# A change to a kernel

A Trainium2 kernel in raw Bass. Each change is traced through the code before it is run; then its result is given, and at the end why.

## The inputs

From the reference program:

~~~python
kernel_name = 'mk_gnn_preln_d1_gnn_r8_d8cb73'
_drawn_inputs = setup_inputs
def setup_inputs(seed: int=0):
    np.random.seed(seed)
    _w = jnp.asarray
    def _rec_inputs():
        import jax
        import jax.numpy as jnp
        _gk = jax.random.key(seed)
        x = -0.0001006 + 1 * jax.random.normal(jax.random.fold_in(_gk, 1), (12500, 48), jnp.float32)
        src = jax.random.randint(jax.random.fold_in(_gk, 2), (400000,), 0, 12500, jnp.int32)
        dst = jnp.minimum((12500 * jax.random.uniform(jax.random.fold_in(_gk, 3), (400000,)) ** 2.0).astype(jnp.int32), 99999)
        _o = jnp.argsort(dst, stable=True)
        src = src[_o]
        dst = dst[_o]
        edge_attr_32 = 0.000189758 + 1.00013 * jax.random.normal(jax.random.fold_in(_gk, 11), (400000, 32), jnp.float32)
        return (x, src, dst, edge_attr_32)
    x, src, dst, edge_attr_32 = _rec_inputs()
    def _L0_gnn_setup():
        import jax, jax.numpy as jnp
        import numpy as np
        N_NODES = 12500
        key = jax.random.key(seed)
        k1, k2, k3, k4, k5, k6 = jax.random.split(key, 6)
        node_dim, edge_dim, hidden = (48, 32, 128)
        E = 200000
        x = jax.random.normal(k1, (N_NODES, node_dim), dtype=jnp.float32)
        edge_index = jax.random.randint(k2, (2, E), 0, N_NODES, dtype=jnp.int64)
        edge_attr = jax.random.normal(k3, (E, edge_dim), dtype=jnp.float32)
        in_dim = 2 * node_dim + edge_dim
        s1 = 1.0 / np.sqrt(in_dim)
        s2 = 1.0 / np.sqrt(hidden)
        W1 = jax.random.uniform(k4, (in_dim, hidden), minval=-s1, maxval=s1, dtype=jnp.float32)
        b1 = jax.random.uniform(k5, (hidden,), minval=-s1, maxval=s1, dtype=jnp.float32)
        W2 = jax.random.uniform(k6, (hidden, node_dim), minval=-s2, maxval=s2, dtype=jnp.float32)
        b2 = jnp.zeros((node_dim,), dtype=jnp.float32)
        return {'x': x, 'edge_index': edge_index, 'edge_attr': edge_attr, 'W1': W1, 'b1': b1, 'W2': W2, 'b2': b2}
    _L0_gnn_all = _L0_gnn_setup()
    _L0_gnn_in = {k: v for k, v in _L0_gnn_all.items() if k in ('W1', 'b1', 'W2', 'b2')}
    del _L0_gnn_all
    return {'x': x, 'src': src, 'dst': dst, 'edge_attr_32': edge_attr_32, 'L0_gnn_W1': _L0_gnn_in['W1'], 'L0_gnn_b1': _L0_gnn_in['b1'], 'L0_gnn_W2': _L0_gnn_in['W2'], 'L0_gnn_b2': _L0_gnn_in['b2']}
def setup_inputs(seed=0):
    import zlib
    import numpy as np
    out = dict(_drawn_inputs(seed))
    spreads = {'L0_gnn_b2': (0.0, 0.1)}
    factors = {}
    for name, (base, spread) in spreads.items():
        noise = np.random.default_rng([zlib.crc32(name.encode()), seed]).standard_normal(out[name].shape)
        drawn = base * np.exp(spread * noise) if base else spread * noise
        out[name] = jnp.asarray(drawn.astype(out[name].dtype))
    for name, factor in factors.items():
        out[name] = (out[name] * factor).astype(out[name].dtype)
    return out
~~~

## The kernel

This version passes the check below. Parts that the changes do not touch are left out, as marked.

~~~python
from contextlib import ExitStack
import concourse.bass as bass
from concourse import mybir
F32 = mybir.dt.float32
I32 = mybir.dt.int32
F32R = mybir.dt.float32r
ALU = mybir.AluOpType
ACT = mybir.ActivationFunctionType
AX = mybir.AxisListType
ds = bass.ds
P = 128
BANK = 512
TILES = 4
SLOTS = 4
WIN = 48
# ... lines 16 to 18 left out
BLOCKS = 9
# ... lines 20 to 27 left out
EARLY = 16
EARLY_A = 32
EARLY_B = 8
# ... lines 31 to 43 left out
def gnn(nc, x_rows, x_main, x_last, x_t, src_t, src_p, dst_t, dst_n, edge_t, w1, b1, w2, b2, out_t):
    feat, n_nodes = x_t.shape
# ... lines 46 to 55 left out
    early_tiles = EARLY * TILES
    p_cols = items * e_cols // P
    span = BLOCKS * P
# ... lines 59 to 65 left out
    chunk_tiles, units = 14, 7
    chunks = node_tiles // chunk_tiles
    e_row = 64
    k_rows = e_row + edge_feat
    h_rows = 2 * feat + 1
    late = 16
    late_groups = late + 2
    front = n_nodes * 95 // 100
    pieces = 5
    front_piece = front // pieces
    gen_cols, gen_k = 500, 5
    rounds = n_nodes // (gen_cols * gen_k)
    assert hidden == P and 0 < last < P and feat == WIN and k_rows <= P
    assert chunks * chunk_tiles == node_tiles and chunk_tiles == 2 * units
    assert n_tiles == ALL_TILES and cycles > EARLY + 5
    assert BLOCKS * PARTS >= node_tiles and RUN_PARTS[0] * words <= BANK and runs == PERIOD
    assert PERIOD == 2 * SLOTS and LEAD == SLOTS and early_tiles == EARLY_A + EARLY_B + EARLY_C
    assert rounds * gen_cols * gen_k == n_nodes and front_piece * pieces == front
    a_table = nc.dram_tensor("a_table", [padded, hidden], F32).ap()
    b_table = nc.dram_tensor("b_table", [padded, hidden], F32).ap()
    dst_row = nc.dram_tensor("dst_row", [P, n_tiles], F32).ap()
    key_row = nc.dram_tensor("key_row", [P, p_cols], F32).ap()
    base_row = nc.dram_tensor("base_row", [1, groups], F32).ap()
    ctx = ExitStack()
    with ctx:
        def sb(name, shape, dt=F32):
            return ctx.enter_context(nc.sbuf_tensor(name, shape, dt))
        def sem(name):
            return ctx.enter_context(nc.semaphore(name))
        nodes = sb("nodes", [P, padded])
        src_sb = sb("src_sb", [P, n_tiles], I32)
        dst_sb = sb("dst_sb", [P, n_tiles], I32)
        dst_rel = sb("dst_rel", [P, n_tiles])
        gath = sb("gath", [P, SLOTS, TILES, hidden])
        lhs = sb("lhs", [k_rows, SLOTS, e_cols])
        rhs = sb("rhs", [k_rows, SLOTS, hidden])
        onehot = sb("onehot", [P, SLOTS, TILES, WIN])
        deg = sb("deg", [WIN, SLOTS])
        b2_deg = sb("b2_deg", [e_row + WIN, 2, feat])
        pair_ident = sb("pair_ident", [e_row + WIN, 2 * WIN])
        sums = sb("sums", [P, 2 * WIN])
        sums_p = sb("sums_p", [P, WIN])
        idx = sb("idx", [P, SLOTS, TILES], I32)
        work = sb("work", [P, node_tiles * feat])
        h_tab = sb("h_tab", [P, BLOCKS * PARTS, words], F32R)
        early_c = sb("early_c", [P, EARLY_C, feat])
        early_stat = sb("early_stat", [P, 5, early_tiles])
        p_hot_sb = sb("p_hot", [P, 2 * chunk_tiles * 2 * feat], F32R)
        early_now = sb("early_now", [P, TILES, feat])
        p_h = sb("p_h", [P, TILES, feat])
        rhs_p = sb("rhs_p", [P, hidden])
        p_b2_deg = sb("p_b2_deg", [P, feat])
        p_deg = sb("p_deg", [P, 1])
        key_sb = sb("key_sb", [P, 3, p_cols])
        key_iota = sb("key_iota", [P, BLOCKS])
        part_from = sb("part_from", [P, PARTS + 1])
        sq_sb = sb("sq_sb", [P, 16, feat])
        stat = sb("stat", [P, 5, chunk_tiles])
        ident_r = sb("ident_r", [P, P], F32R)
        h_t = sb("h_t", [h_rows, HT_SLOTS, 2 * P], F32R)
        w_raw = sb("w_raw", [h_rows, 2, hidden])
        w_ab = sb("w_ab", [h_rows, 2, 2, hidden], F32R)
        w2_sb = sb("w2_sb", [hidden, feat])
        b2_bc = sb("b2_bc", [P, feat])
        ident = sb("ident", [P, P])
        ones_col = sb("ones_col", [P, 1])
        iota_gen = sb("iota_gen", [P, gen_cols])
        iota_part = sb("iota_part", [P, 1])
        base_f = sb("base_f", [1, groups])
        base_i = sb("base_i", [1, groups], I32)
        covered = sb("covered", [P, 1])
        counted = sb("counted", [P, COUNT_PIECES])
        flag = sb("flag", [1, 1], I32)
        late_min = sb("late_min", [1, 2])
        settled = sb("settled", [1, 1], I32)
        gen_idx = sb("gen_idx", [P, 2], I32)
        gen_dst = sb("gen_dst", [P, 2])
        gen_rel = sb("gen_rel", [P, gen_k])
        gen_off = sb("gen_off", [P, gen_k])
        gen_msg = sb("gen_msg", [P, feat])
        out_sb = nodes[0:feat, 0:n_nodes]
        half_stage = chunk_tiles * 2 * hidden
        ab_stage = nodes[:, 0:2 * half_stage].rearrange("p (b j t h) -> p b j t h", b=2, j=chunk_tiles, t=2)
        win_at = 2 * half_stage
        dst_bc = nodes[e_row:e_row + WIN, win_at:win_at + SLOTS * e_cols].rearrange("p (s c) -> p s c", s=SLOTS)
        first_node = nodes[e_row:e_row + WIN, win_at + SLOTS * e_cols:win_at + SLOTS * e_cols + groups]
        bc_at = win_at + SLOTS * e_cols + groups
        base_bc = nodes[:, bc_at:bc_at + groups]
        early_at = bc_at + groups
        early_a = nodes[:, early_at:early_at + EARLY_A * feat].rearrange("p (t f) -> p t f", f=feat)
        gath_cols = gath[:].rearrange("p s t h -> p (s t h)")
        early_b = gath_cols[:, SLOTS * e_cols - EARLY_B * feat:SLOTS * e_cols].rearrange("p (t f) -> p t f", f=feat)
        assert EARLY_B * feat <= e_cols
        pack_low = (key_sb[:, 0:2, :].rearrange("p a c -> p (a c)")[:, 0:chunk_tiles * whole],
                    onehot[:].rearrange("p s t w -> p (s t w)")[:, 0:chunk_tiles * whole])
        spread_i = sq_sb[:].rearrange("p t f -> p (t f)")[:, 0:chunk_tiles * whole].rearrange(
            "p (j w) -> p j w", w=whole).bitcast(I32)
        h_pair = p_hot_sb[:].rearrange("p (b j f) -> p b j f", b=2, j=chunk_tiles)
        early_h = dst_sb[:, 0:early_tiles * feat].bitcast(F32).rearrange("p (t f) -> p t f", f=feat)
        early_parts = ((early_b, 0, EARLY_B), (early_a[:, 0:16, :], EARLY_B, 16), (early_a[:, 16:32, :], EARLY_B + 16, 16),
                       (early_c[:, 0:12, :], EARLY_B + EARLY_A, 12), (early_c[:, 12:24, :], EARLY_B + EARLY_A + 12, 12))
        held = EARLY_B + EARLY_A + 12
        p_dst_bc = nodes[e_row:e_row + WIN, 0:e_cols]
        dst_nat = dst_rel[:]
        gen_oh = h_tab[:].rearrange("p q f -> p (q f)")[:, 0:gen_k * gen_cols].rearrange("p (k c) -> p k c", k=gen_k)
        x_sb = work[:].rearrange("p (j f) -> p j f", f=feat)
        x_sb_i = x_sb.bitcast(I32)
        at = 0
        def part(cols):
            nonlocal at
            at += cols
            assert at <= node_tiles * feat
            return work[:, at - cols:at]
        p_hot = p_hot_sb[:, 0:2 * BLOCKS * P].rearrange("p (b i e) -> p b i e", b=2, i=BLOCKS)
        p_key = part(e_cols)
        assert e_cols <= chunk_tiles * feat
        p_sel = part(2 * PARTS * words).rearrange("p (b w j) -> p b w j", b=2, j=PARTS)
        p_words = part(TILES * words).rearrange("p (t w) -> p t w", t=TILES)
        p_words_i = p_words.bitcast(I32)
        p_low = part(TILES * whole).rearrange("p (t w) -> p t w", t=TILES).bitcast(I32)
        p_bits = part(TILES * whole).rearrange("p (t w) -> p t w", t=TILES).bitcast(I32)
        p_h_i = p_h[:].bitcast(I32)
        p_above = part((PARTS + 1) * TILES).rearrange("p (j t) -> p j t", t=TILES)
        p_mask = part(PARTS * TILES).rearrange("p (j t) -> p j t", t=TILES)
        p_lhs = part(e_cols)
        p_r = part(e_cols).rearrange("p (t h) -> p t h", t=TILES)
        p_onehot = part(TILES * WIN).rearrange("p (t w) -> p t w", t=TILES)
        inside = sq_sb[:].rearrange("p t f -> p (t f)").rearrange("p (b c) -> p b c", b=2)
        gen_z = gath[:, 0, 0, :]
        gen_b = gath[:, 1, 0, :]
        gen_a = gath[:, 2, 0, :]
        gen_zt = gath[:, 3, 0, :]
        ps = ctx.enter_context(nc.psum_tensor("ps", [P, 8, BANK], F32))
        ps_ab = ps[:, 0:4, :].rearrange("p s (j w) -> p s j w", j=2)
        ps_ht = ps[0:2 * feat, 4:6, 0:2 * P]
        ps_z = ps[:, 0:2, :]
        ps_sum = ps[:, 2, 0:2 * WIN]
        ps_out = ps[0:feat, 3, 0:2 * WIN]
        ps_sum_p = ps[:, 2, 2 * WIN:3 * WIN]
        ps_out_p = ps[0:feat, 3, 2 * WIN:3 * WIN]
# ... lines 206 to 211 stand in the diff
        store_of = [k for k, (u0, u1) in enumerate(stores) for _ in range(u0, u1)]
        x_first, x_second, x_rest = sem("x_first"), sem("x_second"), sem("x_rest")
        x_tail, xt_in, pads_zero = sem("x_tail"), sem("xt_in"), sem("pads_zero")
        w_in, we_in, w2_in = sem("w_in"), sem("we_in"), sem("w2_in")
        dst_in, dst_nat_in, src_in = sem("dst_in"), sem("dst_nat_in"), sem("src_in")
        dst_float, dst_row_stored = sem("dst_float"), sem("dst_row_stored")
        tail_zero, ident_zero, ident_ready = sem("tail_zero"), sem("ident_zero"), sem("ident_ready")
        ones_ready, iota_ready, iota_copied = sem("ones_ready"), sem("iota_ready"), sem("iota_copied")
        base_step, base_ready, base_stored, base_spread = sem("base_step"), sem("base_ready"), sem("base_stored"), sem("base_spread")
        rel_ready, pair_zero, pair_ready = sem("rel_ready"), sem("pair_zero"), sem("pair_ready")
        first_ready, inside_step = sem("first_ready"), sem("inside_step")
        cov_summed, flag_ready = sem("cov_summed"), sem("flag_ready")
        settled_step, settled_ready = sem("settled_step"), sem("settled_ready")
        stat_step, var_ready, std_ready, rstd_ready = sem("stat_step"), sem("var_ready"), sem("std_ready"), sem("rstd_ready")
        h_ready, h_turned, ht_ready = sem("h_ready"), sem("h_turned"), sem("ht_ready")
        prod_ready, ab_ready = sem("prod_ready"), sem("ab_ready")
        b_stored = [[sem(f"b_stored{k}_{b}") for b in range(2)] for k in range(len(stores))]
        a_stored = [[sem(f"a_stored{k}_{b}") for b in range(2)] for k in range(len(stores))]
        idx_ready, hot_ready, hott_ready = sem("idx_ready"), sem("hot_ready"), sem("hott_ready")
        gathered = [sem(f"gathered{u}") for u in range(SLOTS)]
        loaded = [sem(f"loaded{u}") for u in range(SLOTS)]
        dst_loaded = [sem(f"dst_loaded{u}") for u in range(SLOTS)]
        z_ready, z_added, r_ready = sem("z_ready"), sem("z_added"), sem("r_ready")
        summed, sums_copied, b2_ready = sem("summed"), sem("sums_copied"), sem("b2_ready")
        folded, out_added = sem("folded"), sem("out_added")
        out_stored = sem("out_stored")
        g_idx_in, g_e_in, g_gathered = sem("g_idx_in"), sem("g_e_in"), sem("g_gathered")
        g_z, g_step, g_r, g_turned, g_rt = sem("g_z"), sem("g_step"), sem("g_r"), sem("g_turned"), sem("g_rt")
        g_prod, g_msg, g_hot, g_sum, g_acc = sem("g_prod"), sem("g_msg"), sem("g_hot"), sem("g_sum"), sem("g_acc")
        key_step, key_stored = sem("key_step"), sem("key_stored")
        hi_ready, lo_ready, wide_zero, w_hi_ready, w_lo_ready = sem("hi_ready"), sem("lo_ready"), sem("wide_zero"), sem("w_hi_ready"), sem("w_lo_ready")
        p_key_in, p_loaded, p_dst_in = sem("p_key_in"), sem("p_loaded"), sem("p_dst_in")
        p_hot_ready, p_run_done, p_above_ready, p_mask_ready = sem("p_hot_ready"), sem("p_run_done"), sem("p_above_ready"), sem("p_mask_ready")
        p_picked, p_h_ready, p_turned, p_lhs_ready = sem("p_picked"), sem("p_h_ready"), sem("p_turned"), sem("p_lhs_ready")
        p_dst_hot, p_dst_hot_t, p_z_ready, p_r_ready = sem("p_dst_hot"), sem("p_dst_hot_t"), sem("p_z_ready"), sem("p_r_ready")
        p_b2_ready, p_summed, p_copied = sem("p_b2_ready"), sem("p_summed"), sem("p_copied")
        p_folded, p_out_added = sem("p_folded"), sem("p_out_added")
        early_in, early_step, early_var = sem("early_in"), sem("early_step"), sem("early_var")
        early_rows = [sem(f"early_rows{q}") for q in range(5)]
        early_std, early_rstd, early_ready = sem("early_std"), sem("early_rstd"), sem("early_ready")
        early_kept = sem("early_kept")
        pack_step, packed, words_kept = sem("pack_step"), sem("packed"), sem("words_kept")
        ident_copied = sem("ident_copied")
        unpack_step, p_unpacked = sem("unpack_step"), sem("p_unpacked")
# ... lines 256 to 258 left out
        dst_flat = dst_row.rearrange("p t -> (p t)").unsqueeze(0)
        key_flat = key_row.rearrange("p t -> (p t)").unsqueeze(0)
# ... lines 261 to 270 left out
        def tile_of(k, it):
            if k < LEAD:
                return early_tiles + within(k)
            k -= LEAD
            c = min(k // PERIOD, cycles - 1)
            return early_tiles + LEAD_TILES + c * CYCLE_TILES + within(k - c * PERIOD) + it * CYCLE_TILES
        def p_tile(c, it):
            return early_tiles + LEAD_TILES + GATHER_TILES + (c + it) * CYCLE_TILES
        kinds = 8
        def by_kind(rows):
            a, b = early_tiles, early_tiles + LEAD_TILES
# ... lines 282 to 309 left out
        def _(sp):
            sp.dma_start(x_sb[:, 0:chunk_tiles, :], x_main[:, 0:chunk_tiles, :]).then_inc(x_first, 16)
            sp.dma_start(x_sb[:, chunk_tiles:2 * chunk_tiles, :], x_main[:, chunk_tiles:2 * chunk_tiles, :]
                         ).then_inc(x_second, 16)
            sp.dma_start(x_sb[:, 2 * chunk_tiles:full, :], x_main[:, 2 * chunk_tiles:full, :]).then_inc(x_rest, 16)
# ... lines 315 to 323 left out
            sp.dma_start(src_sb[:, early_tiles:n_tiles], src_t[:, early_tiles:n_tiles]).then_inc(src_in, 16)
# ... lines 325 to 345 left out
            for c in range(chunks):
# ... lines 347 to 354 left out
                for k, (u0, u1) in enumerate(stores):
                    sp.wait_ge(ab_ready, c * units + u1)
                    j0, j1 = c * chunk_tiles + 2 * u0, c * chunk_tiles + 2 * u1
# ... lines 358 to 377 left out
            def store_front(k):
                part = slice(k * front_piece, (k + 1) * front_piece)
# ... lines 380 to 384 left out
                with sp.If(front_settled > 0):
                    sp.dma_start(out_t[:, part], out_sb[:, part]).then_inc(out_stored, 16)
# ... lines 387 to 452 left out
            with sp.If(front_settled < 1):
                for k in range(pieces):
                    part = slice(k * front_piece, (k + 1) * front_piece)
                    sp.dma_start(out_t[:, part], out_sb[:, part]).then_inc(out_stored, 16)
# ... lines 457 to 460 left out
        def _(pool):
# ... lines 462 to 471 left out
            nc.gpsimd.iota(key_iota[:], [[P, BLOCKS]], base=0, channel_multiplier=1,
# ... lines 473 to 476 left out
            for q, (rows, first, count) in enumerate(early_parts):
                for t in range(count):
# ... lines 479 to 518 left out
        def _(act):
            def root(c):
                act.wait_ge(var_ready, c + 1)
                nc.scalar.activation(stat[:, 3, :], stat[:, 2, :], ACT.Sqrt).then_inc(std_ready, 1)
            def keep_hi(c):
# ... lines 524 to 526 left out
                nc.scalar.copy(h_pair[:, c % 2, :, 0:feat], x_sb[:, c * chunk_tiles:(c + 1) * chunk_tiles, :]).then_inc(hi_ready, 1)
            def keep_words(c):
                part = slice(c * chunk_tiles, (c + 1) * chunk_tiles)
                act.wait_ge(packed, c + 1)
                nc.scalar.copy(h_tab[:, part, 0:feat], x_sb[:, part, :])
                nc.scalar.copy(h_tab[:, part, feat:words], pack_low[c % 2].rearrange("p (j w) -> p j w", w=whole)
# ... lines 533 to 545 left out
            act.dma_start(src_sb[:, 0:early_tiles], src_t[:, 0:early_tiles]).then_inc(early_in, 16)
# ... lines 547 to 634 left out
            def cycle(c, it, first=False, final=False):
                for j in range(PERIOD + EXTRA if final else PERIOD):
# ... lines 637 to 658 left out
                    if first and j == 5:
                        act.wait_ge(early_var, 5)
                        nc.scalar.activation(early_stat[:, 3, held:early_tiles], early_stat[:, 2, held:early_tiles], ACT.Sqrt
                                             ).then_inc(early_std, 1)
                    if c == 1 and j == 5:
                        act.wait_ge(early_ready, 4)
                    if j == 5 and c < EARLY:
                        keep_early(c, it)
                    if j == 6 and not first:
                        rectify_tail(place_p(c - 1, it))
            keep_words(3)
            keep_words(4)
            act.wait_ge(early_var, 4)
            nc.scalar.activation(early_stat[:, 3, 0:held], early_stat[:, 2, 0:held], ACT.Sqrt).then_inc(early_std, 1)
            keep_words(5)
            keep_words(6)
            weigh_b2(0, 0)
            rectify(0, 0)
            act.wait_ge(early_ready, 2)
            act.dma_start(out_sb[:, bc_at:n_nodes], x_t[:, bc_at:n_nodes]).then_inc(xt_in, 16)
            cycle(0, 0, first=True)
            cycle(1, 0)
            with act.Fori(0, EARLY - 2) as it:
                cycle(2, it)
            cycle(EARLY, 0)
            cycle(EARLY + 1, 0)
            with act.Fori(0, cycles - 3 - EARLY) as it:
                cycle(EARLY + 2, it)
            cycle(cycles - 1, 0, final=True)
            for k in range(fetched, fetched + 3):
                weigh_b2(k - 3, 0)
                rectify(k - 3, 0)
                if k % 2 == 0:
                    copy_sums(k - 3, 0)
                if k == fetched:
                    copy_sums_tail(place_p(items - 1, 0))
            act.wait_ge(flag_ready, 1)
            outside = act.value_load(flag[0:1, 0:1], min_val=0, max_val=n_edges)
            with act.If(outside > 0):
                with act.Fori(0, true_tiles) as t:
                    act.wait_ge(g_step, 6 * t + 6)
                    nc.scalar.activation(gen_z, gen_z, ACT.Relu).then_inc(g_r, 1)
                    act.wait_ge(g_turned, t + 1)
                    nc.scalar.copy(gen_zt, ps[:, 1, 0:P]).then_inc(g_rt, 1)
            with act.Else():
                act.nop()
        @block.vector
# ... lines 706 to 717 stand in the diff
                nc.vector.tensor_tensor(sq, xc, xc, ALU.mult).then_inc(stat_step, 1)
                dve.wait_ge(stat_step, 4 * c + 3)
                nc.vector.tensor_reduce(stat[:, 1, :], sq, AX.X, ALU.add).then_inc(stat_step, 1)
                dve.wait_ge(stat_step, 4 * c + 4)
                nc.vector.tensor_scalar(stat[:, 2, :], stat[:, 1, :], 1.0 / feat, EPS, ALU.mult, ALU.add
                                        ).then_inc(var_ready, 1)
                if aside is not None:
                    aside()
# ... lines 726 to 737 stand in the diff
                nc.vector.tensor_tensor(h_pair[:, c % 2, :, feat:2 * feat], x_sb[:, c * chunk_tiles:(c + 1) * chunk_tiles, :],
                                        h_pair[:, c % 2, :, 0:feat].bitcast(F32), ALU.subtract).then_inc(lo_ready, 1)
            def pack_words(c):
                h, low = x_sb_i[:, c * chunk_tiles:(c + 1) * chunk_tiles, :], (1 << LOW_BITS) - 1
                words_i = pack_low[c % 2].rearrange("p (j w) -> p j w", w=whole).bitcast(I32)
                done, n = 5 * c, feat - whole
                if c >= 2:
                    dve.wait_ge(words_kept, c - 1)
                if c:
                    dve.wait_ge(packed, c)
                dve.wait_ge(h_ready, c + 1)
                nc.vector.tensor_scalar(words_i, h[:, :, 0:whole], low, WORD_SHIFT, ALU.bitwise_and,
                                        ALU.logical_shift_left).then_inc(pack_step, 1)
                for q in range(2):
                    field = ((1 << SPLIT_BITS) - 1) << SPLIT_BITS * q
                    nc.vector.tensor_scalar(spread_i[:, :, n * q:n * (q + 1)], h[:, :, whole:feat], field,
                                            FIELD_SHIFT + 2 - SPLIT_BITS * q, ALU.bitwise_and, ALU.logical_shift_left
                                            ).then_inc(pack_step, 1)
                dve.wait_ge(pack_step, done + 3)
                nc.vector.tensor_scalar(spread_i, spread_i, 2, FIELD_MARK, ALU.arith_shift_right, ALU.bitwise_xor
                                        ).then_inc(pack_step, 1)
                dve.wait_ge(hi_ready, c + 1)
                dve.wait_ge(lo_ready, c + 1)
                nc.vector.tensor_scalar(h, h, -(1 << LOW_BITS), None, ALU.bitwise_and).then_inc(pack_step, 1)
                dve.wait_ge(pack_step, done + 5)
                nc.vector.tensor_tensor(words_i, spread_i, words_i, ALU.bitwise_or).then_inc(packed, 1)
# ... lines 764 to 775 stand in the diff
                dve.wait_ge(early_step, 4 * q + 3)
                nc.vector.tensor_reduce(early_stat[:, 1, part], sq, AX.X, ALU.add).then_inc(early_step, 1)
                dve.wait_ge(early_step, 4 * q + 4)
                nc.vector.tensor_scalar(early_stat[:, 2, part], early_stat[:, 1, part], 1.0 / feat, EPS, ALU.mult, ALU.add
                                        ).then_inc(early_var, 1)
            nc.vector.memset(w_raw[:], 0.0).then_inc(pads_zero, 1)
            nc.vector.memset(h_t[2 * feat:h_rows, :, :].bitcast(F32), 1.0).then_inc(pads_zero, 1)
            nc.vector.memset(lhs[0:e_row, :, :], 0.0).then_inc(ones_ready, 1)
            dve.wait_ge(x_first, 16)
            stats(0)
            write_h(0)
            dve.wait_ge(w_hi_ready, 1)
            nc.vector.tensor_tensor(w_ab[:, 1, :, :], w_raw[:], w_ab[:, 0, :, :].bitcast(F32), ALU.subtract
                                    ).then_inc(w_lo_ready, 1)
            dve.wait_ge(x_second, 16)
            def set_pair():
                nc.vector.memset(rhs[0:e_row, :, :], 0.0).then_inc(ones_ready, 1)
                nc.vector.memset(b2_deg[:], 0.0).then_inc(pair_zero, 1)
                nc.vector.memset(pair_ident[:], 0.0).then_inc(pair_zero, 1)
                dve.wait_ge(ident_ready, 1)
                dve.wait_ge(pair_zero, 2)
                nc.vector.tensor_copy(pair_ident[0:WIN, 0:WIN], ident[0:WIN, 0:WIN]).then_inc(pair_ready, 1)
                nc.vector.tensor_copy(pair_ident[e_row:e_row + WIN, WIN:2 * WIN],
                                      ident[e_row:e_row + WIN, e_row:e_row + WIN]).then_inc(pair_ready, 1)
                nc.vector.memset(h_tab[:, node_tiles:BLOCKS * PARTS, :].bitcast(F32), 0.0).then_inc(wide_zero, 1)
            stats(1, 0, set_pair)
            write_h(1)
            dve.wait_ge(x_rest, 16)
            dve.wait_ge(x_tail, 16)
            def find_bases():
                dve.wait_ge(dst_in, 16)
                for tiles, bases in zip(by_kind(dst_sb[0:1, :]), bases_by_kind(base_f[:])):
                    nc.vector.tensor_scalar(bases, tiles[..., 0], float(n_nodes - WIN), None, ALU.min).then_inc(base_step, 1)
                dve.wait_ge(base_step, kinds)
                nc.vector.tensor_copy(base_i[:], base_f[:]).then_inc(base_ready, 1)
            def float_dst():
                dve.wait_ge(dst_nat_in, 16)
                nc.vector.tensor_copy(dst_nat, dst_nat.bitcast(I32)).then_inc(dst_float, 1)
            def split_keys():
                dve.wait_ge(src_in, 32)
                src_f, part_f, key_f = key_sb[:, 0, :].bitcast(I32), key_sb[:, 1, :], key_sb[:, 2, :]
                nc.vector.tensor_scalar(part_f, src_f, 1.0 / span, 0.25 / span - 0.5, ALU.mult, ALU.add).then_inc(key_step, 1)
                dve.wait_ge(key_step, 1)
                nc.vector.tensor_scalar(part_f, part_f, float(3 << 22), None, ALU.add).then_inc(key_step, 1)
# ... lines 820 to 822 left out
                nc.vector.scalar_tensor_tensor(key_f, part_f, -float(span), src_f, ALU.mult, ALU.add).then_inc(key_step, 1)
            def find_rel():
                dve.wait_ge(base_spread, 16)
                dve.wait_ge(iota_ready, 4)
                nc.vector.tensor_scalar(first_node[:], base_bc[0:WIN, :], iota_part[0:WIN, :], None, ALU.add
                                        ).then_inc(first_ready, 1)
                dve.wait_ge(dst_row_stored, 16)
                for rel, tiles, bases in zip(by_kind(dst_rel[:]), by_kind(dst_sb[:]), bases_by_kind(base_bc)):
                    nc.vector.tensor_tensor(rel, tiles, bases.unsqueeze(len(tiles.shape) - 1).to_broadcast(tiles.shape),
                                            ALU.subtract).then_inc(rel_ready, 1)
            def count_inside(q):
                a, b = q * n_tiles // COUNT_PIECES, (q + 1) * n_tiles // COUNT_PIECES
                rel, inner = dst_rel[:, a:b], inside[:, q % 2, 0:b - a]
                nc.vector.tensor_scalar(inner, rel, 0.0, None, ALU.is_ge).then_inc(inside_step, 1)
                dve.wait_ge(inside_step, 2 * q + 1)
                nc.vector.scalar_tensor_tensor(inner, rel, float(WIN), inner, ALU.is_lt, ALU.mult,
                                               accum_out=counted[:, q:q + 1]).then_inc(inside_step, 1)
            def sum_inside():
                dve.wait_ge(inside_step, 2 * COUNT_PIECES)
                nc.vector.tensor_reduce(covered[:], counted[:], AX.X, ALU.add).then_inc(inside_step, 1)
                nc.vector.tensor_reduce(late_min[:, 0:1], base_f[:, groups - late_groups:groups], AX.X, ALU.min
                                        ).then_inc(settled_step, 1)
                dve.wait_ge(settled_step, 1)
                nc.vector.tensor_scalar(late_min[:, 1:2], late_min[:, 0:1], float(front), None, ALU.is_ge
                                        ).then_inc(settled_step, 1)
            def set_flags():
                dve.wait_ge(cov_summed, 1)
                nc.vector.tensor_scalar(flag[:], ps_cov, -1.0, float(n_edges), ALU.mult, ALU.add
                                        ).then_inc(flag_ready, 1)
                dve.wait_ge(settled_step, 2)
                dve.wait_ge(flag_ready, 1)
                nc.vector.scalar_tensor_tensor(settled[:], flag[:], 0.0, late_min[:, 1:2], ALU.is_equal, ALU.mult
                                               ).then_inc(settled_ready, 1)
            def float_and_split():
                float_dst()
                split_keys()
            def pack_and_early():
                pack_words(0)
                early_stats(0)
            asides = {2: find_bases, 3: float_and_split, 4: pack_and_early, 5: lambda: pack_words(1), 6: lambda: pack_words(2)}
            for c in range(2, chunks):
                stats(c, c - 1, asides.get(c))
                write_h(c)
            split_lo(chunks - 1)
# ... lines 867 to 880 stand in the diff
                part = slice(first, first + count)
                dve.wait_ge(early_std, 2)
                nc.vector.reciprocal(early_stat[:, 4, part], early_stat[:, 3, part]).then_inc(early_rstd, 1)
                dve.wait_ge(early_rstd, 2)
                nc.vector.scalar_tensor_tensor(early_h[:, part, :], rows, 0.0,
                                               early_stat[:, 4, part].unsqueeze(2).to_broadcast([P, count, feat]),
                                               ALU.max, ALU.mult).then_inc(early_ready, 1)
            def make_hot(k, it):
                s, u, n = it * PERIOD + k, k % SLOTS, step_tiles(k)
                if k >= SLOTS:
                    dve.wait_ge(summed, s - SLOTS + 1)
                nc.vector.tensor_tensor(
                    onehot[:, u, 0:n, :], iota_ps.unsqueeze(1).to_broadcast([P, n, WIN]),
                    dst_rel[:, ds(tile_of(k, it), n)].unsqueeze(2).to_broadcast([P, n, WIN]),
                    ALU.is_equal).then_inc(hot_ready, 1)
            def make_hot_t(k, it):
                s, g, u = it * PERIOD + k, group_of(k, it), k % SLOTS
                dve.wait_ge(dst_loaded[u], 16 * fills(k, it))
                dve.wait_ge(loaded[u], 32 * fills(k, it))
                if k >= SLOTS:
                    dve.wait_ge(z_ready, s - SLOTS + 1)
                    dve.wait_ge(b2_ready, s - SLOTS + 1)
                cols = step_tiles(k) * P
                nc.vector.tensor_scalar(lhs[0:WIN, u, 0:cols], dst_bc[:, u, 0:cols], first_node[:, ds(g, 1)], None,
                                        ALU.is_equal, ALU.add, accum_out=deg[:, u:u + 1]).then_inc(hott_ready, 1)
            def add_z(k, it):
                s, u = it * PERIOD + k, k % SLOTS
                dve.wait_ge(z_ready, s + 1)
                n = step_tiles(k)
                dve.wait_ge(gathered[u], 16 * n * fills(k, it))
                z = gath[:, u, 0:n, :].rearrange("p t h -> p (t h)")
                nc.vector.tensor_tensor(z, ps_z[:, k % 2, 0:n * P], z, ALU.add).then_inc(z_added, 1)
            def add_out(k, it, after_p=None, beside_p=None):
                bases = [dve.value_load(base_i[0:1, ds(group_of(k - 1 + h, it), 1)], min_val=0, max_val=n_nodes - WIN)
                         for h in range(2)]
                dve.wait_ge(folded, it * (PERIOD // 2) + k // 2 + 1)
                if beside_p is not None:
                    dve.wait_ge(p_folded, beside_p + 1)
                if after_p is not None:
                    dve.wait_ge(p_out_added, after_p + 1)
                for h in range(2):
                    if k > 1 or h:
                        dve.wait_ge(out_added, it * PERIOD + k - 1 + h)
                    nc.vector.tensor_tensor(out_sb[:, ds(bases[h], WIN)], ps_out[:, h * WIN:(h + 1) * WIN],
                                            out_sb[:, ds(bases[h], WIN)], ALU.add).then_inc(out_added, 1)
            def key_hot(t, c, it):
# ... lines 927 to 933 left out
                nc.vector.tensor_tensor(
                    p_hot[:, t % 2, :, :], p_key[:, t * P:(t + 1) * P].unsqueeze(1).to_broadcast([P, BLOCKS, P]),
                    key_iota_ps.unsqueeze(2).to_broadcast([P, BLOCKS, P]), ALU.is_equal).then_inc(p_hot_ready, 1)
            def part_masks(c, it):
# ... lines 938 to 940 left out
                nc.vector.tensor_tensor(
                    p_above, src_sb[:, ds(p_tile(c, it), TILES)].unsqueeze(1).to_broadcast([P, PARTS + 1, TILES]),
                    part_from[:].unsqueeze(2).to_broadcast([P, PARTS + 1, TILES]), ALU.is_ge).then_inc(p_above_ready, 1)
# ... lines 944 to 948 left out
            def sum_picked(t, c, it):
# ... lines 950 to 953 left out
                nc.vector.tensor_reduce(p_words[:, t, :], p_sel[:, t % 2, :, :], AX.X, ALU.add
# ... lines 955 to 978 left out
            def dst_hot_tail(tile, place, first=False):
                if not first:
                    dve.wait_ge(p_summed, place)
                nc.vector.tensor_tensor(
                    p_onehot, iota_ps.unsqueeze(1).to_broadcast([P, TILES, WIN]),
                    dst_rel[:, ds(tile, TILES)].unsqueeze(2).to_broadcast([P, TILES, WIN]),
                    ALU.is_equal).then_inc(p_dst_hot, 1)
            def dst_hot_t_tail(g, place, first=False):
# ... lines 987 to 991 left out
                nc.vector.tensor_scalar(p_lhs[e_row:e_row + WIN, :], p_dst_bc, first_node[:, ds(g, 1)], None,
                                        ALU.is_equal, ALU.add, accum_out=p_deg[e_row:e_row + WIN, :]
                                        ).then_inc(p_dst_hot_t, 1)
            def add_out_tail(g, place, it, k):
# ... lines 996 to 998 left out
                nc.vector.tensor_tensor(out_sb[:, ds(base, WIN)], ps_out_p, out_sb[:, ds(base, WIN)], ALU.add
# ... lines 1000 to 1099 left out
            with dve.If(outside > 0):
                dve.wait_ge(iota_ready, 6)
                with dve.Fori(0, true_tiles) as t:
# ... lines 1103 to 1108 left out
                    nc.vector.tensor_scalar(gen_dst[:, 0:1], gen_dst[:, 1:2], -1.0, 1.0, ALU.mult, ALU.add
                                            ).then_inc(g_step, 1)
                    dve.wait_ge(g_step, 6 * t + 3)
                    nc.vector.scalar_tensor_tensor(gen_dst[:, 1:2], gen_idx[:, 1:2], 1.0, gen_dst[:, 0:1],
                                                   ALU.add, ALU.mult).then_inc(g_step, 1)
                    dve.wait_ge(g_step, 6 * t + 4)
                    nc.vector.scalar_tensor_tensor(gen_rel[:], gen_dst[:, 1:2].to_broadcast([P, gen_k]), -1.0,
                                                   gen_off[:], ALU.add, ALU.subtract)
                    dve.wait_ge(g_gathered, 32 * (t + 1))
                    dve.wait_ge(g_z, t + 1)
                    nc.vector.tensor_tensor(gen_z, ps[:, 0, 0:hidden], gen_b, ALU.add).then_inc(g_step, 1)
                    dve.wait_ge(g_step, 6 * t + 5)
                    nc.vector.tensor_tensor(gen_z, gen_z, gen_a, ALU.add).then_inc(g_step, 1)
                    dve.wait_ge(g_prod, t + 1)
                    nc.vector.tensor_tensor(gen_msg[:], ps[:, 2, 0:feat], b2_bc[:], ALU.add).then_inc(g_msg, 1)
                    dve.wait_ge(g_step, 6 * t + 6)
                    dve.sem_inc(waited)
                    with dve.Fori(0, rounds) as r:
                        k = t * rounds + r
                        nc.vector.tensor_tensor(gen_oh[:], iota_gen[:].unsqueeze(1).to_broadcast([P, gen_k, gen_cols]),
                                                gen_rel[:].unsqueeze(2).to_broadcast([P, gen_k, gen_cols]),
# ... lines 1130 to 1133 left out
                        part = out_sb[:, ds(r * (gen_k * gen_cols), gen_k * gen_cols)].rearrange(
                            "p (k n) -> p k n", k=gen_k)
                        nc.vector.tensor_tensor(part, ps[0:feat, 3:3 + gen_k, 0:gen_cols], part, ALU.add).then_inc(g_acc, 1)
# ... lines 1137 to 1140 left out
        def _(pe):
# ... lines 1142 to 1195 left out
            def run_p(r, c, it):
# ... lines 1197 to 1199 left out
                for i in range(BLOCKS):
                    first, m = i + RUN_PARTS[0] * BLOCKS * q, RUN_PARTS[q]
                    mm = nc.tensor.matmul(
                        ps_run[:, q, 0:m * words].rearrange("p (j w) -> p j w", j=m), p_hot[:, t % 2, i, :],
                        h_tab[:, first:first + BLOCKS * (m - 1) + 1:BLOCKS, :],
                        start=(i == 0), stop=(i == BLOCKS - 1))
# ... lines 1206 to 1295 left out
            with pe.If(outside > 0):
                pe.wait_ge(out_added, fetched)
                pe.wait_ge(p_out_added, items + EARLY)
                with pe.Fori(0, true_tiles) as t:
                    pe.wait_ge(g_e_in, 16 * (t + 1))
                    pe.sem_inc(waited)
                    nc.tensor.matmul(ps[:, 0, 0:hidden], lhs[e_row:k_rows, 1, 0:P], rhs[e_row:k_rows, 0, :],
                                     start=True, stop=True).then_inc(g_z, 1)
                    pe.wait_ge(g_r, t + 1)
                    nc.tensor.transpose(ps[:, 1, 0:P], gen_z, ident[:]).then_inc(g_turned, 1)
                    pe.wait_ge(g_rt, t + 1)
                    nc.tensor.matmul(ps[:, 2, 0:feat], gen_zt, w2_sb[:], start=True, stop=True).then_inc(g_prod, 1)
                    pe.wait_ge(g_msg, t + 1)
                    pe.sem_inc(waited)
                    with pe.Fori(0, rounds) as r:
                        pe.wait_ge(g_hot, t * rounds + r + 1)
                        for k in range(gen_k):
                            mm = nc.tensor.matmul(ps[0:feat, 3 + k, 0:gen_cols], gen_msg[:], gen_oh[:, k, :].bitcast(F32),
# ... lines 1314 to 1347 left out
~~~

## The check

Each version is built for the chip and then run in the instruction-level simulator with its race detector on. The run must end, and the outputs must be finite and agree with the reference within bounds. A version can fail by a data race, a semaphore race, a deadlock, NaN or inf, wrong values, a read of memory that it has not written, or a refusal by the build. The simulator fills memory that was never written with NaN and refuses most reads of bytes that still belong to an earlier tile. The race detector takes semaphore waits and drains, with what follows from them, as order. Queue order serves between TensorE's matmuls and transposes, except in the row-tile case below; on another engine it does not order a compute instruction's write after an earlier compute instruction's read, whatever the distance. It also counts as data races, when nothing orders them, two engines on one PSUM bank and 32-partition quadrant, reads included; two matmuls from different row tiles of one tiling mode into one bank and quadrant; and two Pool instructions in which different Q7 cores both read or both write the same 16 partitions, the cores being counted from each operand's start partition. A wait on an engine's compute instruction covers its earlier compute instructions. Most reads of SBUF or PSUM bytes last written under another tensor's name are refused, padding included.

## Change 1, to the kernel above

~~~diff
--- before.py
+++ after.py
@@ -206,6 +206,10 @@
         ps_cov = ps[0:1, 4, 0:1]
         ps_run = ps[:, 4:6, 0:RUN_PARTS[0] * words]
         ps_p = ps[:, 6, :]
+        mean_ps = ps[:, 6, 0:chunk_tiles]
+        rstd_ps = ps[:, 6, chunk_tiles:2 * chunk_tiles]
+        early_mean_ps = ps[:, 6, 2 * chunk_tiles:2 * chunk_tiles + held]
+        early_rstd_ps = ps[:, 6, 2 * chunk_tiles + held:2 * chunk_tiles + 2 * held]
         iota_ps = ps[:, 7, 0:WIN]
         key_iota_ps = ps[:, 7, WIN:WIN + BLOCKS]
         stores = ((0, 3), (3, 7))
@@ -706,12 +710,12 @@
         def _(dve):
             def stats(c, between=None, aside=None):
                 xc = x_sb[:, c * chunk_tiles:(c + 1) * chunk_tiles, :]
-                nc.vector.tensor_reduce(stat[:, 0, :], xc, AX.X, ALU.add).then_inc(stat_step, 1)
+                nc.vector.tensor_reduce(mean_ps, xc, AX.X, ALU.add).then_inc(stat_step, 1)
                 if between is not None:
                     split_lo(between)
                 dve.wait_ge(stat_step, 4 * c + 1)
                 nc.vector.scalar_tensor_tensor(
-                    xc, stat[:, 0, :].unsqueeze(2).to_broadcast([P, chunk_tiles, feat]), -1.0 / feat, xc,
+                    xc, mean_ps.unsqueeze(2).to_broadcast([P, chunk_tiles, feat]), -1.0 / feat, xc,
                     ALU.mult, ALU.add).then_inc(stat_step, 1)
                 dve.wait_ge(stat_step, 4 * c + 2)
                 sq = sq_sb[:, 0:chunk_tiles, :]
@@ -726,12 +730,12 @@
                 dve.wait_ge(std_ready, c + 1)
                 if c:
                     dve.wait_ge(h_ready, c)
-                nc.vector.reciprocal(stat[:, 4, :], stat[:, 3, :]).then_inc(rstd_ready, 1)
+                nc.vector.reciprocal(rstd_ps, stat[:, 3, :]).then_inc(rstd_ready, 1)
             def write_h(c):
                 dve.wait_ge(rstd_ready, c + 1)
                 nc.vector.scalar_tensor_tensor(
                     x_sb[:, c * chunk_tiles:(c + 1) * chunk_tiles, :], x_sb[:, c * chunk_tiles:(c + 1) * chunk_tiles, :], 0.0,
-                    stat[:, 4, :].unsqueeze(2).to_broadcast([P, chunk_tiles, feat]),
+                    rstd_ps.unsqueeze(2).to_broadcast([P, chunk_tiles, feat]),
                     ALU.max, ALU.mult).then_inc(h_ready, 1)
             def split_lo(c):
                 dve.wait_ge(hi_ready, c + 1)
@@ -764,12 +768,13 @@
             def early_stats(q):
                 xc, first, count = early_parts[q]
                 part = slice(first, first + count)
+                mean = early_mean_ps[:, part] if first < held else early_stat[:, 0, part]
                 sq = sq_sb[:, 0:count, :]
                 dve.wait_ge(early_rows[q], 16 * count)
-                nc.vector.tensor_reduce(early_stat[:, 0, part], xc, AX.X, ALU.add).then_inc(early_step, 1)
+                nc.vector.tensor_reduce(mean, xc, AX.X, ALU.add).then_inc(early_step, 1)
                 dve.wait_ge(early_step, 4 * q + 1)
                 nc.vector.scalar_tensor_tensor(
-                    xc, early_stat[:, 0, part].unsqueeze(2).to_broadcast([P, count, feat]), -1.0 / feat, xc,
+                    xc, mean.unsqueeze(2).to_broadcast([P, count, feat]), -1.0 / feat, xc,
                     ALU.mult, ALU.add).then_inc(early_step, 1)
                 dve.wait_ge(early_step, 4 * q + 2)
                 nc.vector.tensor_tensor(sq, xc, xc, ALU.mult).then_inc(early_step, 1)
@@ -867,14 +872,14 @@
             find_rel()
             def write_early():
                 dve.wait_ge(early_std, 1)
-                nc.vector.reciprocal(early_stat[:, 4, 0:held], early_stat[:, 3, 0:held]).then_inc(early_rstd, 1)
+                nc.vector.reciprocal(early_rstd_ps, early_stat[:, 3, 0:held]).then_inc(early_rstd, 1)
                 dve.wait_ge(early_rstd, 1)
                 dve.wait_ge(rel_ready, kinds)
                 for rows, first, count in ((early_b, 0, EARLY_B), (early_a, EARLY_B, EARLY_A),
                                            (early_c[:, 0:12, :], EARLY_B + EARLY_A, 12)):
                     part = slice(first, first + count)
                     nc.vector.scalar_tensor_tensor(early_h[:, part, :], rows, 0.0,
-                                                   early_stat[:, 4, part].unsqueeze(2).to_broadcast([P, count, feat]),
+                                                   early_rstd_ps[:, part].unsqueeze(2).to_broadcast([P, count, feat]),
                                                    ALU.max, ALU.mult).then_inc(early_ready, 1)
             def write_last_early():
                 rows, first, count = early_parts[4]
~~~

### Trace

1. The hunks in order.
- Hunk 1 adds four views of `ps`, all in bank 6, which `ps_p = ps[:, 6, :]` also names: `mean_ps`, `rstd_ps`, `early_mean_ps`, `early_rstd_ps`.
- Hunk 2, `stats`: the sum is written to and read from `mean_ps` instead of `stat[:, 0, :]`; semaphore `stat_step`.
- Hunk 3, `stats` and `write_h`: the reciprocal goes to `rstd_ps` instead of `stat[:, 4, :]`; semaphores `rstd_ready`, `h_ready`.
- Hunk 4, `early_stats`: the sum goes to `early_mean_ps[:, part]` when `first < held`, else it stays in `early_stat[:, 0, part]`; semaphore `early_step`.
- Hunk 5, `write_early`: the reciprocal goes to `early_rstd_ps`, read by three `scalar_tensor_tensor` calls; semaphores `early_rstd`, `early_ready`.
- No instruction, wait or increment is added or removed.

2. Columns. `chunk_tiles` is 14 and `held = EARLY_B + EARLY_A + 12` = 8 + 32 + 12 = 52. So `mean_ps` is columns 0:14, `rstd_ps` 14:28, `early_mean_ps` 28:80, `early_rstd_ps` 80:132. The ranges are disjoint and end below `BANK` = 512. `held` is set just after `early_parts`, before the PSUM views. No memory is added.

3. Are the operands legal? The Trainium skill, "PSUM — Partial Sum Buffer", states that VectorE may write PSUM with 4-byte dtypes, and that one VectorE instruction may take at most one tensor input from PSUM; a second reads as zeros with no error. `ps` is `F32`. Each changed `scalar_tensor_tensor` has one PSUM input. The other is `xc`, `x_sb` or `rows`, views of `work`, `gath`, `nodes` or `early_c`, all SBUF. The scalars `-1.0 / feat` and `0.0` are immediates. The reciprocals read SBUF (`stat[:, 3, :]`, `early_stat[:, 3, 0:held]`) and write PSUM. All operands start at partition 0 and span 128. Only `nc.vector` touches the four names, so neither GpSimd nor a DMA gains a PSUM operand.

4. `mean_ps`, read after write. The reduce of chunk c raises `stat_step` to 4c+1 and `dve.wait_ge(stat_step, 4 * c + 1)` precedes the reader. With 98 node tiles and 14 a chunk, c runs 0 to 6: the waits are 1, 13 for c = 3, and 25 for c = 6. All 14 columns are written before being read, under the name `ps`.

5. `mean_ps`, write after read. Can the reduce of chunk c+1 overwrite the sum while chunk c's subtraction reads it? That subtraction raises `stat_step` to 4c+2, and `dve.wait_ge(stat_step, 4 * c + 2)` follows directly: 2 for c = 0, 14 for c = 3, 22 for c = 5. The next reduce stands after that wait.

6. `rstd_ps`. `write_h(c)` opens with `dve.wait_ge(rstd_ready, c + 1)`, met by the reciprocal of chunk c alone. Can the reciprocal of chunk c overwrite what `write_h(c - 1)` reads? `if c: dve.wait_ge(h_ready, c)` precedes it, and `write_h(c - 1)` is the c-th increment: 1 for c = 1, 6 for c = 6. Chunk 0 has no earlier reader. ScalarE's `root` uses `stat[:, 2, :]` and `stat[:, 3, :]`, which stay in SBUF.

7. `early_mean_ps`. `early_parts` gives (first, count) = (0, 8), (8, 16), (24, 16), (40, 12), (52, 12). Parts 0 to 3 have `first < 52` and land in bank columns 28:36, 36:52, 52:68, 68:80; part 3 ends at 52, the view's width. Part 4 has `first` = 52, fails `first < held`, and uses `early_stat[:, 0, 52:64]`, written by its own reduce. The reader waits `early_step >= 4q+1`: 1, 5, 9, 13, 17. Each part has its own columns, so nothing is overwritten. `early_stats(0)` runs as the aside of `stats(4)`, between uses of `mean_ps` and `rstd_ps`, in different columns and on one engine, so it is no two-engine collision.

8. `early_rstd_ps`. The reciprocal waits `early_std >= 1`, the Sqrt over `0:held` that waits `early_var >= 4`, and writes all 52 columns. `dve.wait_ge(early_rstd, 1)` precedes the readers of 0:8, 8:40 and 40:52. `write_last_early` keeps `early_stat[:, 4, 52:64]`, which it writes itself and reads after `early_rstd >= 2`. In the printed code the abandoned slices `stat[:, 0]`, `stat[:, 4]`, `early_stat[:, 0, 0:52]` and `early_stat[:, 4, 0:52]` have only the readers that the diff moves.

9. Bank 6 against other engines. The check counts two unordered engines on one bank and quadrant as a race, whatever the columns. Which printed lines touch bank 6?
- `ps_ab` is banks 0:4, `ps_ht` and `ps_run` banks 4:6, which ends at 5; `ps_cov` is bank 4; `iota_ps` and `key_iota_ps` are bank 7. The node phase's named views leave bank 6 out.
- The fallback matmuls write `ps[0:feat, 3 + k, 0:gen_cols]`, k = 0 to 4, so bank 6 at k = 3. They follow `pe.wait_ge(out_added, fetched)`, a wait on late VectorE instructions, which covers the earlier ones.
- `ps_p` has no printed user; the TensorE lines 1142 to 1195, 1197 to 1199 and 1206 to 1295, the ScalarE lines 547 to 634 and the call sites of `early_stats(1..3)` and `write_early` are left out.

10. What the printed ScalarE stream fixes about timing. It waits `early_var >= 4`, so parts 0 to 3 have finished with `early_mean_ps` before anything that follows there. It then waits `act.wait_ge(early_ready, 2)` before `cycle(0, 0, first=True)`. That covers every VectorE instruction through the second reader of `early_rstd_ps`, including all of `stats` and `write_h`. The third reader (columns 120:132) raises `early_ready` to 3 and is not covered by that wait. `act.wait_ge(early_ready, 4)` at `c == 1 and j == 5` covers it, but `keep_early(0, 0)` at j = 5 of cycle 0 comes earlier, and its body is not printed. `rectify_tail` is skipped in the first cycle by `not first`. The statistics that run late, beside cycle 0 (`early_var >= 5` at j = 5), are those of part 4, and the diff keeps these out of PSUM.

11. TensorE's first write to `ps_p`. Any TensorE wait on a VectorE instruction issued after `write_early` covers all the new accesses. The printed VectorE producers for that path (`p_hot_ready`, `p_dst_hot`, `p_dst_hot_t`) are defined after `write_early`, but a definition is not a call, so the order cannot be read off. The printed lines show no access to bank 6 by another engine before those points.

12. Leftover data. VectorE writes leave numbers in columns 0:132 and do not change the written-bits. A matmul into `ps_p` that lacks `start=True` could add onto them. Every printed matmul whose flags are visible opens its group with `start=True` or `start=(i == 0)`; the flags of the `ps_p` matmuls are among the omitted lines.

13. Weighing. Steps 2 to 8 show legal operands, full writes before reads, unchanged arithmetic and a wait for every same-engine hazard. No fault is certain on any schedule. One is possible: a bank-6 race between the third reader of `early_rstd_ps` and the first user of `ps_p`. That read is the riskiest new access. Its data is closed by `dve.wait_ge(early_rstd, 1)`, and the bank, for ScalarE's later instructions, by `act.wait_ge(early_ready, 4)` from j = 5 of cycle 1 on; the earlier steps and TensorE depend on omitted lines. A build refusal or stale accumulation ranks lower. The forecast is that this version passes.

Verdict before the run: it passes the check (chance of passing: 77 in 100).

### Result

The version passed the check. It also gave the right result on a Trainium2 chip.

## Why change 1 passed

A near version failed with a data race:

~~~text
PsumBankConflict: PSUM bank conflict (core 0): Activation READ(ps) and the earlier DVE WRITE(ps) both use PSUM bank 7, partitions 0-31, and nothing orders them: the earlier instruction is DVE instruction #68 and engine Activation is only synchronized with DVE instructions through #61.
Prior Instruction I-4405 : DVE TensorReduce wait:S[early_rows0]>=128 out=[dt.float32@ps_set+3711:[[4096, 128], [1, 8]]] in=[dt.float32@gath_set+1664:[[2048, 128], [48, 8], [1, 48]]] op=AluOpType.add axis=AxisListType.X  update:S[early_step]++1
[cut]
~~~

From that version to this one (the hunks that bear on the fault; 4 others are left out):

~~~diff
--- before.py
+++ after.py
@@ -110,4 +110,5 @@
         h_tab = sb("h_tab", [P, BLOCKS * PARTS, words], F32R)
         early_c = sb("early_c", [P, EARLY_C, feat])
+        early_stat = sb("early_stat", [P, 5, early_tiles])
         p_hot_sb = sb("p_hot", [P, 2 * chunk_tiles * 2 * feat], F32R)
         early_now = sb("early_now", [P, TILES, feat])
@@ -120,4 +121,5 @@
         part_from = sb("part_from", [P, PARTS + 1])
         sq_sb = sb("sq_sb", [P, 16, feat])
+        stat = sb("stat", [P, 5, chunk_tiles])
         ident_r = sb("ident_r", [P, P], F32R)
         h_t = sb("h_t", [h_rows, HT_SLOTS, 2 * P], F32R)
@@ -205,11 +207,10 @@
         ps_run = ps[:, 4:6, 0:RUN_PARTS[0] * words]
         ps_p = ps[:, 6, :]
+        mean_ps = ps[:, 6, 0:chunk_tiles]
+        rstd_ps = ps[:, 6, chunk_tiles:2 * chunk_tiles]
+        early_mean_ps = ps[:, 6, 2 * chunk_tiles:2 * chunk_tiles + held]
+        early_rstd_ps = ps[:, 6, 2 * chunk_tiles + held:2 * chunk_tiles + 2 * held]
         iota_ps = ps[:, 7, 0:WIN]
         key_iota_ps = ps[:, 7, WIN:WIN + BLOCKS]
-        stat_at = WIN + BLOCKS
-        early_stat_at = stat_at + 5 * chunk_tiles
-        stat = ps[:, 7, stat_at:early_stat_at].rearrange("p (q j) -> p q j", q=5)
-        early_stat = ps[:, 7, early_stat_at:early_stat_at + 5 * early_tiles].rearrange("p (q t) -> p q t", q=5)
-        assert early_stat_at + 5 * early_tiles <= BANK
         stores = ((0, 3), (3, 7))
         store_of = [k for k, (u0, u1) in enumerate(stores) for _ in range(u0, u1)]
@@ -768,10 +769,11 @@
                 xc, first, count = early_parts[q]
                 part = slice(first, first + count)
+                mean = early_mean_ps[:, part] if first < held else early_stat[:, 0, part]
                 sq = sq_sb[:, 0:count, :]
                 dve.wait_ge(early_rows[q], 16 * count)
-                nc.vector.tensor_reduce(early_stat[:, 0, part], xc, AX.X, ALU.add).then_inc(early_step, 1)
+                nc.vector.tensor_reduce(mean, xc, AX.X, ALU.add).then_inc(early_step, 1)
                 dve.wait_ge(early_step, 4 * q + 1)
                 nc.vector.scalar_tensor_tensor(
-                    xc, early_stat[:, 0, part].unsqueeze(2).to_broadcast([P, count, feat]), -1.0 / feat, xc,
+                    xc, mean.unsqueeze(2).to_broadcast([P, count, feat]), -1.0 / feat, xc,
                     ALU.mult, ALU.add).then_inc(early_step, 1)
                 dve.wait_ge(early_step, 4 * q + 2)
~~~

The change holds because of which statistics it moves, and into which bank. The rule is the check's: two unordered engines on one PSUM bank and quadrant race, whatever the columns. The Trainium skill, "PSUM — Partial Sum Buffer", reports the same collision on trn2.

The near version put all of `stat` and `early_stat` in `ps[:, 7, ...]`, including `stat[:, 2, :]` and `stat[:, 3, :]`, which ScalarE's `root` reads and writes. In the message, I-4405 waits `early_rows0>=128` (16 × 8): the first reduce of `early_stats(0)`, the aside of `stats(4)`. Its output starts at 3711 = 7 × 512 + 48 + 9 + 70, the start of `early_stat`. The ScalarE reader is cut off, but the message's numbers identify it as the Sqrt of `root(4)`, which waits only `var_ready >= 5`, raised before `aside()`: `pack_words(0)` issues six VectorE instructions between that raise and the reduce, which fits #61 and #68. Its columns differ, its bank does not.

The same reduce stands here with no new wait. It is protected by `stat = sb("stat", ...)` and `early_stat = sb("early_stat", ...)`, which keep the Sqrt operands in SBUF, and by `early_mean_ps = ps[:, 6, ...]`, a bank where the printed code shows only VectorE during that phase. `if first < held` keeps part 4 out of bank 6; no run shown here tests a version without it.

The trace in hindsight. The forecast was right. Steps 6 and 9 decided it: `root` uses "`stat[:, 2, :]` and `stat[:, 3, :]`, which stay in SBUF", and no printed instruction of another engine touches bank 6 before the fallback matmuls. Step 7 looked at the aside `early_stats(0)` only against VectorE's own accesses; the trace did not set it beside the Sqrt of `root(4)`, where the near version failed.

Steps 10 to 12 rested on left-out lines: `keep_early`, the users of `ps_p` and their `start` flags. Step 4's 98 node tiles was inferred from 12500 nodes. The pass settles, for this run, the cycle-0 race of steps 10 and 13 and the stale accumulation of step 12; neither appeared, and the chip result was right.

To carry over. When small statistics move from SBUF into PSUM, list every engine that touches the chosen bank, not only the chosen columns. Then check what VectorE issues between raising a semaphore and waiting for the other engine's answer, since that work runs unordered beside it.
